# A change to a kernel

A Trainium2 kernel in Tile for eight cores. Each change is traced through the code before it is run; then its result is given, and at the end why.

## The inputs

From the reference program:

~~~python
kernel_name = 'mk_seq_preln_d2_jaxref_r4_a160ed'
~~~

The reference program's inputs, by name, type and shape, before any split over the cores:

~~~text
L0_attn_x: bfloat16 [2, 2048, 256]
L0_attn_Wqkv: bfloat16 [768, 256]
L0_attn_Wproj: bfloat16 [256, 256]
L0_attn_bproj: bfloat16 [256]
L0_ffn_gate_w: bfloat16 [8, 256]
L0_ffn_w1: bfloat16 [8, 256, 256]
L0_ffn_w3: bfloat16 [8, 256, 256]
L0_ffn_w2: bfloat16 [8, 256, 256]
L1_attn_Wq: bfloat16 [256, 256]
L1_attn_Wk: bfloat16 [256, 256]
L1_attn_Wv: bfloat16 [256, 256]
L1_attn_Wo: bfloat16 [256, 256]
L1_ffn_centroid: bfloat16 [8, 256]
L1_ffn_Wg: bfloat16 [8, 256, 684]
L1_ffn_bg: bfloat16 [8, 684]
L1_ffn_W1: bfloat16 [8, 256, 684]
L1_ffn_b1: bfloat16 [8, 684]
L1_ffn_W2: bfloat16 [8, 684, 256]
L1_ffn_b2: bfloat16 [8, 256]
~~~

## The kernel

This version passes the check below. Parts that the changes do not touch are left out, as marked.

~~~python
import math
import ml_dtypes
import numpy as np
from concourse import mybir
BF = mybir.dt.bfloat16
F32 = mybir.dt.float32
U32 = mybir.dt.uint32
AF = mybir.ActivationFunctionType
OP = mybir.AluOpType
AX = mybir.AxisListType
ALL = [list(range(8))]
CORES = ("core_a", "core_b", "hbm")
def input_shard_spec():
    return {
        "L0_attn_x": (None, CORES, None),
        "L0_ffn_w1": (CORES, None, None),
        "L0_ffn_w3": (CORES, None, None),
        "L0_ffn_w2": (CORES, None, None),
        "L1_attn_Wq": (CORES, None),
        "L1_attn_Wk": (CORES, None),
        "L1_attn_Wv": (CORES, None),
        "L1_attn_Wo": (CORES, None),
    }
def _consts():
    r = np.arange(128)
    ident = np.eye(128)
    same = (r[:, None] // 16) == (r[None, :] // 16)
# ... lines 28 to 34 left out
    iota = np.tile(np.arange(8.0)[None, :], (128, 1))
# ... lines 36 to 40 left out
def kernel(tc, ins, outs):
    nc = tc.nc
    V, S, G, T, Y = nc.vector, nc.scalar, nc.gpsimd, nc.tensor, nc.sync
# ... lines 44 to 48 left out
    with ExitStack() as es:
        cp = es.enter_context(tc.sbuf_pool(name="const", bufs=1))
        sp = es.enter_context(tc.sbuf_pool(name="small", bufs=3))
        wp = es.enter_context(tc.sbuf_pool(name="work0", bufs=1))
# ... lines 53 to 55 left out
        ET = mybir.EngineType
        es.enter_context(tc.manual_schedule(engines={ET.PE, ET.Activation, ET.DVE, ET.Pool}))
        rot = [0]
        def pm(shape, dt, name):
            rot[0] = (rot[0] + 1) % 3
            return px(shape, dt, name) if rot[0] == 2 else pg(shape, dt, name)
        def pg(shape, dt, name):
            return pp.tile(shape, dt, name=name, tag="gu", bufs=2)
        def px(shape, dt, name):
            return pp.tile(shape, dt, name=name, tag="x", bufs=1)
        def psc(shape, dt, name):
            return pp.tile(shape, dt, name=name, tag="sc", bufs=2)
        xin = l0.tile([128, 4, 256], BF, name="xin")
        Y.dma_start(out=xin[:], in_=ins["L0_attn_x"].rearrange("b (i p) d -> p (b i) d", p=128))
        cb = cp.tile([128, 264], BF, name="cb")
        S.dma_start(out=cb[:], in_=cb_d[:, :])
        rows = l0.tile([1, 256], BF, name="rows")
        S.dma_start(out=rows[:], in_=ins["L0_attn_bproj"][:].rearrange("(o d) -> o d", o=1))
        wl = l0.tile([128, 3, 2, 256], BF, name="wl")
        wqkv = l0.tile([128, 6, 256], BF, name="wqkv", tag="wqkv")
        cf = cp.tile([128, cf_np.shape[1]], F32, name="cf")
# ... lines 77 to 81 left out
        wa = l0.tile([128, 256], BF, name="wa")
        for m, nm in enumerate(("Wq", "Wk", "Wv", "Wo")):
            Y.dma_start(out=wa[32 * m:32 * m + 32, :], in_=ins["L1_attn_" + nm][:, :])
        wpr = l0.tile([128, 2, 256], BF, name="wpr")
        Y.dma_start(out=wpr[:], in_=ins["L0_attn_Wproj"].rearrange("(c p) d -> p c d", p=128))
        gc = cp.tile([16, 256], BF, name="gc")
        Y.dma_start(out=gc[0:8, :], in_=ins["L0_ffn_gate_w"][:, :])
        Y.dma_start(out=gc[8:16, :], in_=ins["L1_ffn_centroid"][:, :])
        brow = cp.tile([128, 128], BF, name="brow")
# ... lines 91 to 94 left out
        b2r = cp.tile([8, 256], BF, name="b2r")
# ... lines 96 to 106 left out
        onesb = cp.tile([1, 128], BF, name="onesb")
        V.memset(onesb[:], 1.0)
        vext = l0.tile([128, 4, 2, 129], BF, name="vext")
        V.memset(vext[:, :, :, 128:129], 1.0)
        vmes, kmes, kall, vall = [], [], [], []
        for b in range(2):
            vmes.append(cp.tile([128, 2, 16, 17], BF, name=f"vme{b}"))
            kmes.append([cp.tile([128, 256], BF, name=f"kme0{g}") for g in range(2)] if b == 0 else [cp.tile([128, 512], BF, name="kme1")])
            kall.append([cp.tile([128, 8, 256], BF, name=f"ka0{g}") for g in range(2)] if b == 0 else [cp.tile([128, 8, 512], BF, name="ka1")])
            vall.append(cp.tile([128, 8, 544], BF, name=f"va{b}"))
            V.memset(vmes[b][:, :, :, 16:17], 1.0)
        def keys(b, g):
            return kall[0][g][:] if b == 0 else kall[1][0][:].rearrange("p r (g t) -> p r g t", g=2)[:, :, g]
        wg = cp.tile([128, 2, 43 * 128], BF, name="wg")
        wu = cp.tile([128, 2, 43 * 128], BF, name="wu")
        def load_gu():
            for c in range(2):
                for w, nm in ((wg, "L1_ffn_Wg"), (wu, "L1_ffn_W1")):
                    for h in range(2):
                        Y.dma_start(out=w[:, c, h * 2736:(h + 1) * 2736].rearrange("p (e h) -> p e h", e=4),
                                    in_=ins[nm][4 * h:4 * h + 4, c * 128:(c + 1) * 128, :].rearrange("e p h -> p e h"))
        span = [(684 * e // 128, (684 * e + 683) // 128) for e in range(8)]
        need = [b // 4 for _, b in span]
        last_q = (43 - 1) // 4
        x1 = cp.tile([128, 4, 256], F32, name="x1")
        x2 = cp.tile([128, 4, 256], F32, name="x2")
        neglead, lead1 = cf[:, 181:182], cf[:, 182:183]
        EPS = 1e-6
        def ln(src, n, tag):
            st = sp.tile([128, n, 6], F32, name="st", tag="st" + tag)
            mv = sp.tile([128, n, 2], F32, name="mv", tag="mv" + tag)
            for t in range(n):
                V.bn_stats(st[:, t], src(t))
            for t in range(n):
                V.bn_aggr(mv[:, t], st[:, t])
            rs = sp.tile([128, n], F32, name="rs", tag="rs" + tag)
            ve = sp.tile([128, n], F32, name="ve", tag="ve" + tag)
            V.tensor_scalar(ve[:], mv[:, :, 1], 1e-5, None, op0=OP.add)
            G.tensor_tensor(rs[:], ve[:], eneg[:, :n], op=OP.pow)
            return mv, rs
        def pw(src, n, tag):
            o = sp.tile([128, n], F32, name="pw", tag="pw" + tag)
            G.tensor_tensor(o[:], src, epos[:, :n], op=OP.pow)
            return o
        def top2(lg, tag):
            m8 = sp.tile([128, 8], F32, name="m8", tag="m8" + tag)
            i8 = sp.tile([128, 8], U32, name="i8", tag="i8" + tag)
            f8 = sp.tile([128, 2], F32, name="f8", tag="f8" + tag)
            V.max(m8[:], lg)
            V.max_index(i8[:], m8[:], lg)
            V.tensor_copy(f8[:], i8[:, 0:2])
            return m8, f8
        def weights(dst, f8, th, half):
            w01 = sp.tile([128, 2], F32, name="w01", tag="w01")
            V.tensor_scalar(w01[:, 0:1], th[:], 0.5 * half, 0.5 * half, op0=OP.mult, op1=OP.add)
            V.tensor_scalar(w01[:, 1:2], th[:], -0.5 * half, 0.5 * half, op0=OP.mult, op1=OP.add)
            t1 = sp.tile([128, 8], F32, name="t1", tag="t1")
            t2 = sp.tile([128, 8], F32, name="t2", tag="t2")
            V.tensor_scalar(t1[:], iota8, f8[:, 0:1], w01[:, 0:1], op0=OP.is_equal, op1=OP.mult)
            V.tensor_scalar(t2[:], iota8, f8[:, 1:2], w01[:, 1:2], op0=OP.is_equal, op1=OP.mult)
            V.tensor_add(dst, t1[:], t2[:])
        def bcast(dst, src):
            with tc.collective(replica_groups=ALL, shared_outs=[dst[:]], sems=1) as cc:
                (r0,) = cc.sems
                n = cc.remote_dma_broadcast_einops(dst[:], src, remote_sem=r0, repeat="R p f -> S p R f")
                cc.wait_inc(r0, n, acquire=[dst[:]])
        wqkvT = l0.tile([128, 2, 768], BF, name="wqkvT")
        xnTs = [l0.tile([128, 2, 256], BF, name=f"xnT{b}") for b in range(2)]
        wmA = l0.tile([128, 1024], BF, name="wmA")
        wmB = l0.tile([128, 768], BF, name="wmB")
        wallA = cp.tile([128, 8, 1024], BF, name="wallA", tag="wallA")
        wallB = cp.tile([128, 8, 768], BF, name="wallB", tag="wallB")
# ... lines 179 to 186 left out
        xn = l0.tile([128, 4, 256], BF, name="xn")
# ... lines 188 to 206 left out
        phk = l0.tile([128, 4, 256], BF, name="phk")
        kvs = l0.tile([128, 4, 17], F32, name="kvs")
        kva = l0.tile([128, 8, 68], F32, name="kva")
# ... lines 210 to 217 left out
        qT = l0.tile([128, 2, 512], BF, name="qT")
        eq = l0.tile([128, 2, 512], BF, name="eq", tag="wqkv")
# ... lines 220 to 226 left out
        for b in range(2):
            kvp = kvps[b]
            ek = l0.tile([128, 2, 256], BF, name="ek", bufs=2)
# ... lines 230 to 234 left out
        for b in range(2):
# ... lines 236 to 240 left out
            km = l0.tile([128, 2, 8, 16], BF, name="km", bufs=2)
# ... lines 242 to 252 left out
        bbs = l0.tile([128, 256], BF, name="bbs")
# ... lines 254 to 266 left out
        wprT = l0.tile([128, 2, 256], BF, name="wprT")
# ... lines 268 to 272 left out
        gcT = cp.tile([128, 2, 16], BF, name="gcT")
# ... lines 274 to 277 left out
        kvr = l0.tile([128, 4, 17], F32, name="kvr")
        V.tensor_reduce(kvr[:].rearrange("p a b -> p (a b)"), kva[:].rearrange("p r f -> p f r"), axis=AX.X, op=OP.add)
        kvbd = l0.tile([128, 4, 8, 17], BF, name="kvbd")
# ... lines 281 to 283 left out
        def out0(b):
# ... lines 285 to 291 left out
            den = sp.tile([128, 2, 16], F32, name="den")
            V.tensor_scalar(den[:], o17[:, :, :, 16], 1e-6, None, op0=OP.add)
            V.reciprocal(den[:], den[:])
            oa = l0.tile([128, 2, 16, 16], BF, name="oa", bufs=2)
# ... lines 296 to 302 left out
            oT = l0.tile([128, 2, 2, 128], BF, name="oT", bufs=2)
# ... lines 304 to 306 left out
            for i in range(2):
                for c in range(2):
                    T.matmul(pj[:, i], oT[:, i, c], wprT[:, c], start=(c == 0), stop=(c == 1))
            V.tensor_add(x1[:, 2 * b:2 * b + 2], pj[:], x1[:, 2 * b:2 * b + 2])
            yield
        we0 = cp.tile([128, 4, 8], F32, name="we0")
        x2Ts = {}
        def moe0_head(b):
            mv, rs = ln(lambda t: x1[:, 2 * b + t], 2, "b")
            yield
            xms = []
            for i in range(2):
                xm = wp.tile([128, 256], BF, name="xm", bufs=2)
                xms.append(xm)
                V.tensor_scalar(xm[:], x1[:, 2 * b + i], mv[:, i, 0:1], rs[:, i:i + 1], op0=OP.subtract, op1=OP.mult)
            yield
            x2T = wp.tile([128, 2, 256], BF, name="x2T", bufs=2)
            x2Ts[b] = x2T
            tpm = pm([128, 2, 256], BF, "tpm")
            for i in range(2):
                for c in range(2):
                    T.transpose(tpm[:, c, i * 128:(i + 1) * 128], xms[i][:, c * 128:(c + 1) * 128], ident)
            S.copy(x2T[:], tpm[:])
            yield
        def moe0_route(b):
# ... lines 332 to 338 left out
            m8 = sp.tile([128, 2, 8], F32, name="rm8")
            i8 = sp.tile([128, 2, 8], U32, name="ri8")
            f8 = sp.tile([128, 2, 2], F32, name="rf8")
            dif = sp.tile([128, 2], F32, name="rdif")
# ... lines 343 to 349 left out
            th = sp.tile([128, 2], F32, name="rth")
            S.activation(th[:], dif[:], AF.Tanh, scale=0.5)
            yield
            w = sp.tile([128, 2, 2], F32, name="rw")
            V.tensor_scalar(w[:, 0], th[:], 0.5 * half, 0.5 * half, op0=OP.mult, op1=OP.add)
            V.tensor_scalar(w[:, 1], th[:], -0.5 * half, 0.5 * half, op0=OP.mult, op1=OP.add)
            tk = sp.tile([128, 2, 2, 8], F32, name="rtk")
# ... lines 357 to 361 left out
        def moe0_gu(b, e, defer=False):
# ... lines 363 to 368 left out
            sg = l0.tile([128, 2, 256], BF, name="sg", bufs=2)
            S.activation(sg[:], gu[:, 0], AF.Silu)
            def product():
                hh = wp.tile([128, 2, 256], BF, name="hh", bufs=3)
                V.tensor_mul(hh[:], sg[:], gu[:, 1])
                return hh
            return product if defer else product()
        def moe0_dn(b, e, hh, alloc):
            dp = alloc([128, 2, 256], F32, "dp")
            for i in range(2):
                for f in range(2):
                    T.matmul(dp[:, i], hh[:, f, i * 128:(i + 1) * 128], wallB[:, e, f * 256:(f + 1) * 256], start=(f == 0), stop=(f == 1))
            if alloc is not px and (b == 1 or e < 6):
                ys = l0.tile([128, 2, 256], BF, name="ys", bufs=2)
                for i in range(2):
                    S.mul(ys[:, i], dp[:, i], we0[:, 2 * b + i, e:e + 1])
                G.tensor_add(x1[:, 2 * b:2 * b + 2], x1[:, 2 * b:2 * b + 2], ys[:])
                return
            for i in range(2):
                t = 2 * b + i
                V.scalar_tensor_tensor(x1[:, t], dp[:, i], we0[:, t, e:e + 1], x1[:, t], op0=OP.mult, op1=OP.add)
        EARLY = 3
        def moe0_late(b):
            x2T = x2Ts[b]
            prev = None
            for e in range(EARLY, 8):
                gu = []
                for k in range(2):
                    gp = pg([128, 2, 256], F32, "g0")
                    for f in range(2):
                        for c in range(2):
                            T.matmul(gp[:, f], wallA[:, e, k * 512 + c * 256 + f * 128:k * 512 + c * 256 + f * 128 + 128], x2T[:, c], start=(c == 0), stop=(c == 1))
                    gu.append(gp)
                    if k == 0:
                        th = wp.tile([128, 2, 256], BF, name="th0", bufs=2)
                        S.activation(th[:], gp[:], AF.Tanh, scale=0.5)
                        yield
                ga = wp.tile([128, 2, 256], BF, name="ga0", bufs=2)
                V.scalar_tensor_tensor(ga[:], th[:], 1.0, gu[0][:], op0=OP.add, op1=OP.mult)
                hh = wp.tile([128, 2, 256], BF, name="hh", bufs=3)
                V.scalar_tensor_tensor(hh[:], ga[:], 0.5, gu[1][:], op0=OP.mult, op1=OP.mult)
                if prev is not None:
                    moe0_dn(b, e - 1, prev, px)
                prev = hh
                yield
            yield
            moe0_dn(b, 7, prev, px)
            yield
        waT = cp.tile([128, 2, 4, 256], BF, name="waT")
        qpad = cp.tile([128, 2, 2, 4, 256], BF, name="qpad")
        qss = []
        qwait = [False]
        def prep(b):
            st = sp.tile([128, 2, 6], F32, name="pst")
            mv = sp.tile([128, 2, 2], F32, name="pmv")
            for i in range(2):
                V.bn_stats(st[:, i], x1[:, 2 * b + i])
            for i in range(2):
                V.bn_aggr(mv[:, i], st[:, i])
            rs = sp.tile([128, 2], F32, name="prs")
            V.tensor_scalar(rs[:], mv[:, :, 1], 1e-5, None, op0=OP.add)
# ... lines 430 to 432 left out
            spt = wp.tile([128, 2, 256], F32, name="spt", bufs=1)
            ss = sp.tile([128, 2], F32, name="ss")
            sqj = wp.tile([128, 256], BF, name="sqj", bufs=1)
# ... lines 436 to 443 left out
            rt3 = sp.tile([128, 3, 2], F32, name="rt3")
# ... lines 445 to 452 left out
            z = sp.tile([128, 2], F32, name="z")
            w_ = sp.tile([128, 2], F32, name="w_")
            V.tensor_scalar(z[:], rt3[:, 0], 1.0 + EPS, None, op0=OP.max)
            V.tensor_add(w_[:], z[:], rt3[:, 1])
            lnw = sp.tile([128, 2], F32, name="lnw")
            d0 = sp.tile([128, 2], F32, name="d0")
            dn = sp.tile([128, 2], F32, name="dn")
# ... lines 460 to 466 left out
            fv = sp.tile([128, 2], F32, name="fv")
            V.scalar_tensor_tensor(fv[:], lnw[:], 0.001, dn[:], op0=OP.max, op1=OP.mult)
            vb = wp.tile([128, 2, 256], BF, name="vb")
# ... lines 470 to 473 left out
            vT = wp.tile([128, 2, 256], BF, name="vT")
# ... lines 475 to 480 left out
            def projmm(which):
                pr = pm([128, 2, 256], F32, "pr")
                for g in range(2):
                    for c in range(2):
                        T.matmul(pr[:, g], waT[:, c, which, g * 128:(g + 1) * 128], vT[:, c], start=(c == 0), stop=(c == 1))
                return pr
            def proj(which, pr=None):
                cl = wp.tile([128, 2, 256], BF, name="cl", bufs=2)
                pr = pr or projmm(which)
                V.tensor_scalar(cl[:], pr[:], lo5, hi5, op0=OP.max, op1=OP.min)
                sq = wp.tile([128, 2, 256], BF, name="sq", bufs=2)
                V.tensor_mul(sq[:], cl[:], cl[:])
                return cl, sq
            def vproj():
                vp = pm([128, 2, 256], F32, "vp")
                for i in range(2):
                    for c in range(2):
                        T.matmul(vp[:, i], vT[:, c, i * 128:(i + 1) * 128], waT[:, c, 2], start=(c == 0), stop=(c == 1))
                return vp
            def vfin(vp, cpy):
                cpy(vmes[b][:, :, :, 0:16], vp[:].rearrange("p i (h m) -> p i h m", h=16))
                bcast(vall[b], vmes[b][:].rearrange("p a b c -> p (a b c)"))
            qs = wp.tile([128, 2, 256], BF, name="qs", bufs=2)
            qss.append(qs)
            if b == 0:
                def mm(dst, which, g):
                    for c in range(2):
                        T.matmul(dst, waT[:, c, which, g * 128:(g + 1) * 128], vT[:, c], start=(c == 0), stop=(c == 1))
                def clip(pr, shape, tags):
                    cl = wp.tile(shape, BF, name="clh", tag=tags[0], bufs=2)
                    V.tensor_scalar(cl[:], pr[:], lo5, hi5, op0=OP.max, op1=OP.min)
                    sq = wp.tile(shape, BF, name="sqh", tag=tags[1], bufs=2)
                    return cl, sq
                def lead(sq, shape, alloc, tag):
                    sm = alloc(shape, F32, "sm")
                    T.matmul(sm[:], bsum, sq[:], start=True, stop=True)
                    x0 = wp.tile(shape, BF, name="x0h", tag=tag, bufs=2)
                    S.activation(x0[:], sm[:], AF.Sqrt, bias=xb1)
                    return x0
                def kfin(g, x0, cl):
                    V.scalar_tensor_tensor(kmes[0][g][:], x0, neglead, cl, op0=OP.mult, op1=OP.add)
                    bcast(kall[0][g], kmes[0][g][:])
                def qfin(g, x0, cl):
                    V.scalar_tensor_tensor(qs[:, g], x0, lead1, cl, op0=OP.mult, op1=OP.add)
                    for p_ in range(4):
                        V.tensor_scalar(qpad[:, 0, g, p_], qs[:, g], par[p_], None, op0=OP.mult)
# ... lines 527 to 546 left out
                qfin(1, xx[:, 1], c1[:, 1])
                return
            xe = wp.tile([128, 2, 2, 8, 16], BF, name="xe", bufs=1)
            V.memset(xe[:], 0.0)
            def roots(sq, sign):
                sm = px([128, 2, 2, 8], F32, "smt")
                for i in range(2):
                    for g in range(2):
                        T.matmul(sm[:, i, g], sq[:, g, i * 128:(i + 1) * 128], hsum, start=True, stop=True)
                yield
                sr = sp.tile([128, 32], F32, name="sr")
                V.tensor_scalar(sr[:], sm[:].rearrange("p a b c -> p (a b c)"), 1.0 + EPS, None, op0=OP.add)
                yield
                for k in range(4):
                    G.tensor_tensor(sr[:, 8 * k:8 * k + 8], sr[:, 8 * k:8 * k + 8], epos[:, 0:1].to_broadcast([128, 8]), op=OP.pow)
                    yield
                    if sign > 0:
                        yield
                yield
                V.tensor_scalar(xe[:, :, :, :, 0], sr[:].rearrange("p (a b c) -> p a b c", a=2, b=2), sign, None, op0=OP.mult)
                yield
                xt = px([128, 2, 256], BF, "xt")
                for i in range(2):
                    for g in range(2):
                        T.transpose(xt[:, g, i * 128:(i + 1) * 128], xe[:, i, g].rearrange("p h m -> p (h m)"), ident)
                roots_out.append(xt)
            roots_out = []
            clk, sqk = proj(1)
            yield
            vp = vproj()
            yield
            vfin(vp, V.tensor_copy)
            yield
            clq, sqq = proj(0)
            yield
            yield from roots(sqk, -1.0)
            V.tensor_add(kmes[1][0][:].rearrange("p (a b) -> p a b", a=2), roots_out[0][:], clk[:])
            bcast(kall[1][0], kmes[1][0][:])
            qwait[0] = True
            yield
            qwait[0] = False
            yield from roots(sqq, 1.0)
            V.tensor_add(qs[:], roots_out[1][:], clq[:])
            yield
            for p_ in range(4):
                V.tensor_scalar(qpad[:, b, :, p_], qs[:], par[p_], None, op0=OP.mult)
            yield
        def drain(it):
            for _ in it:
                pass
        def chain(*its):
            for it in its:
                yield from it
        bcol = cp.tile([128, 2, 43], BF, name="bcol")
        bcolf = cp.tile([128, 2, 43], F32, name="bcolf")
        csqb = cp.tile([128, 8], F32, name="csqb")
        def late_consts():
            tpb = pm([128, 128], BF, "tpb")
            T.transpose(tpb[:], brow[:], ident)
            yield
            V.tensor_scalar(bcol[:, 0], tpb[:, 0:43], 0.5, None, op0=OP.mult)
            V.tensor_copy(bcol[:, 1], tpb[:, 64:64 + 43])
            for k in range(2):
                V.tensor_copy(bcolf[:, k], tpb[:, 64 * k:64 * k + 43])
            csq = sp.tile([16, 1], F32, name="csq")
            cj = wp.tile([16, 256], BF, name="cj")
            V.scalar_tensor_tensor(cj[:], gc[:], 1.0, gc[:], op0=OP.mult, op1=OP.mult, accum_out=csq[:])
            cdg = sp.tile([16, 16], F32, name="cdg")
            V.tensor_scalar(cdg[:], id16, csq[:], None, op0=OP.mult)
            yield
            cq_p = pm([128, 16], F32, "cq_p")
            T.matmul(cq_p[:], onesf[0:16, :], cdg[:], start=True, stop=True)
            yield
            V.tensor_copy(csqb[:], cq_p[:, 8:16])
            yield
        def idle(n):
            for _ in range(n):
                yield
        def wat_copies():
            wat = wallB[:, :, 512:768].rearrange("p r (c m e) -> p c m r e", c=2, m=4)
            for c in range(2):
                for m in range(4):
                    G.tensor_copy(waT[:, c, m].rearrange("p (r e) -> p r e", r=8), wat[:, c, m])
                yield
        o0, o1, h0 = out0(0), out0(1), moe0_head(0)
        h1 = moe0_head(1)
        for it in (o0, o1, o0, o0, o1, o0, o1, h0, o1, h0, h0, h1):
            next(it)
        drain(wat_copies())
# ... lines 636 to 647 left out
        for k, _ in enumerate(p0):
# ... lines 649 to 661 left out
        def load_wd():
            for h, es_ in enumerate(((0, 1, 3, 4), (2, 5, 6, 7))):
                n = sum(span[e][1] - span[e][0] + 1 for e in es_)
                wd = cp.tile([128, n, 256], BF, name=f"wd{h}", tag=("wallB", "wallA")[h])
                base, edges = 0, set()
                for e in es_:
                    j0, j1 = span[e]
                    wds[e] = (wd, base)
                    if 684 * e > 128 * j0:
                        edges.add(base)
                    edges.add(base + j1 - j0)
                    base += j1 - j0 + 1
                for k in sorted(edges):
                    V.memset(wd[:, k], 0.0)
                yield
                for e in es_:
                    j0, j1 = span[e]
                    k, w = wds[e][1], ins["L1_ffn_W2"][e]
                    r0 = 0
                    if 684 * e > 128 * j0:
                        r0 = 128 * (j0 + 1) - 684 * e
                        Y.dma_start(out=wd[128 - r0:128, k], in_=w[0:r0])
                        k += 1
                    m = (684 - r0) // 128
                    Y.dma_start(out=wd[:, k:k + m], in_=w[r0:r0 + 128 * m].rearrange("(c p) d -> p c d", p=128))
                    if r0 + 128 * m < 684:
                        Y.dma_start(out=wd[0:684 - r0 - 128 * m, k + m], in_=w[r0 + 128 * m:684])
            yield
        def gate_gu():
            V.memset(wg[:, :, 5472:5504], 0.0)
            V.memset(wu[:, :, 5472:5504], 0.0)
            for w in (wg, wu):
                for c in range(2):
                    for h in range(2):
                        V.tensor_copy(w[0:1, c, h * 2736:h * 2736 + 1], vall[0][0:1, 0, 0:1])
            load_gu()
        cond = []
        def flag():
            mx = sp.tile([128, 5], F32, name="mx")
            for k, kt in enumerate(kmes[0] + kmes[1]):
                V.tensor_reduce(mx[:, k:k + 1], kt[:], axis=AX.X, op=OP.min)
                yield from idle(3)
            for b in range(2):
                V.tensor_reduce(mx[:, 3 + b:4 + b], qss[b][:].rearrange("p a b -> p (a b)"), axis=AX.X, op=OP.max)
                yield from idle(3)
            m2 = sp.tile([128, 2], F32, name="m2")
            V.tensor_reduce(m2[:, 0:1], mx[:, 0:3], axis=AX.X, op=OP.min)
            V.tensor_reduce(m2[:, 1:2], mx[:, 3:5], axis=AX.X, op=OP.max)
            fl = cp.tile([128, 8, 2], F32, name="fl")
            bcast(fl, m2[:])
            for _ in range(5):
                yield
            fm = sp.tile([128, 2], BF, name="fm")
            V.tensor_reduce(fm[:, 0:1], fl[:, :, 0], axis=AX.X, op=OP.min)
            V.tensor_reduce(fm[:, 1:2], fl[:, :, 1], axis=AX.X, op=OP.max)
            yield
            ft = px([1, 2, 128], BF, "ft")
            for k in range(2):
                T.transpose(ft[:, k], fm[:, k:k + 1], ident)
            f2_ = sp.tile([1, 2], F32, name="f2_")
            V.tensor_reduce(f2_[:, 0:1], ft[:, 0], axis=AX.X, op=OP.min)
            V.tensor_reduce(f2_[:, 1:2], ft[:, 1], axis=AX.X, op=OP.max)
            V.tensor_scalar(f2_[:, 0:1], f2_[:, 0:1], -1.0, f2_[:, 1:2], op0=OP.mult, op1=OP.mult)
            V.tensor_scalar(f2_[:, 0:1], f2_[:, 0:1], 80.0, None, op0=OP.is_gt)
            bad = cp.tile([1, 1], mybir.dt.int32, name="bad")
            V.tensor_copy(bad[:], f2_[:, 0:1])
            yield
            yield
            cond.append(nc.values_load(bad[0:1, 0:1], min_val=0, max_val=1))
            yield
        steps = [(blk, g, r, c) for blk in range(4) for g in range(2) for r in range(8) for c in range(2)]
        scs, pts, avs, osb = {}, {}, {}, {}
        def emit_scores(s):
            blk, g, r, c = steps[s]
            b, i = blk // 2, blk % 2
            kk = keys(b, g)
            sc = psc([128, 2, 4, 128], F32, "scr")
            for j in range(2):
                T.matmul(sc[:, j], kk[64 * j:64 * j + 64, r, c * 128:(c + 1) * 128],
                         qpad[64 * j:64 * j + 64, b, g, :, i * 128:(i + 1) * 128], start=True, stop=True)
            scs[s] = sc
        def emit_exp(s):
            pt = wq.tile([128, 2, 4, 128], BF, name="pt", bufs=3 + 2)
            S.activation(pt[:].rearrange("p a b c -> p (a b c)"), scs.pop(s)[:].rearrange("p a b c -> p (a b c)"), AF.Exp, scale=0.25)
            pts[s] = pt
        def emit_av(s):
            blk, g, r, c = steps[s]
            first = s % 32 == 0
            last = s % 32 == 31
            if first:
                avs[blk] = pp.tile([128, 16, 17], F32, name="av", tag="av", bufs=1)
            av = avs[blk]
            vv = vall[blk // 2][:].rearrange("p r (c h m) -> p r c h m", c=2, h=16)
            pt = pts.pop(s)
            for j in range(2):
                for p_ in range(4):
                    h = 8 * g + 4 * j + p_
                    T.matmul(av[:, h], pt[:, j, p_], vv[:, r, c, h], start=first, stop=(r == 7 and c == 1), skip_group_check=True)
                    first = False
            if last:
                rec = sp.tile([128, 16], F32, name="rec")
                V.reciprocal(rec[:], av[:, :, 16])
                o_sb = wq.tile([128, 16, 16], BF, name="o_sb")
                V.tensor_mul(o_sb[:], av[:, :, 0:16], rec[:].unsqueeze(2).to_broadcast([128, 16, 16]))
                osb[blk] = o_sb
        info = {}
        def pro(t, gap=1, last=False):
# ... lines 769 to 773 left out
            oT = wq.tile([128, 2, 128], BF, name="oT2", bufs=1)
# ... lines 775 to 779 left out
            o2s = wq.tile([128, 256], F32, name="o2s", bufs=1)
            V.tensor_copy(o2s[:], o2[:])
            junk = wq.tile([128, 256], F32, name="junk", bufs=1)
            n2 = sp.tile([128, 1], F32, name="n2")
# ... lines 784 to 786 left out
            ex = sp.tile([128, 1], F32, name="ex")
# ... lines 788 to 790 left out
            ri = sp.tile([128, 2], F32, name="ri")
# ... lines 792 to 795 left out
            sh = sp.tile([128, 1], F32, name="sh")
# ... lines 797 to 799 left out
            s2 = sp.tile([128, 1], F32, name="s2")
# ... lines 801 to 810 left out
            xm = wq.tile([128, 256], BF, name="xm2", bufs=1)
# ... lines 812 to 816 left out
            x3T = wq.tile([128, 2, 128], BF, name="x3T")
            V.tensor_copy(x3T[:], tp[:])
            x3h = x3T
            if not last:
                x3h = wq.tile([128, 2, 128], BF, name="x3h")
                V.tensor_scalar(x3h[:], tp[:], 0.5, None, op0=OP.mult)
            xf = wq.tile([128, 256], F32, name="xf2", bufs=1)
            V.tensor_scalar(xf[:], x2[:, t], mv[:, 0, 0:1], rs[:, 0:1], op0=OP.subtract, op1=OP.mult)
            xsq = sp.tile([128, 1], F32, name="xsq")
            V.scalar_tensor_tensor(junk[:], xf[:], 1.0, xf[:], op0=OP.mult, op1=OP.mult, accum_out=xsq[:])
            we = sp.tile([128, 8], F32, name="we1")
# ... lines 828 to 832 left out
            d2 = sp.tile([128, 8], F32, name="d2")
# ... lines 834 to 839 left out
            dif = sp.tile([128, 1], F32, name="dif2")
            V.tensor_sub(dif[:], ds[:, 0:1], ds[:, 1:2])
            yield
            th = sp.tile([128, 1], F32, name="th")
# ... lines 844 to 846 left out
            web = sp.tile([128, 8], BF, name="web")
            V.tensor_copy(web[:], we[:])
            yield
            wtp = px([8, 128], BF, "wtp")
            T.transpose(wtp[:], web[:], ident)
            weT = sp.tile([8, 128], BF, name="weT")
            V.tensor_copy(weT[:], wtp[:])
            yield
            bp = px([128, 256], F32, "bp")
            T.matmul(bp[:], weT[:], b2r[:], start=True, stop=True)
            V.tensor_add(x2[:, t], bp[:], x2[:, t])
            yield
        def chunks(q):
            return range(4 * q, min(4 * q + 4, 43))
        def gmm(dst, w, q, xT):
            for k, j in enumerate(chunks(q)):
                for c in range(2):
                    T.matmul(dst[:, k], w[:, c, 128 * j:128 * j + 128], xT[:, c], start=(c == 0), stop=(c == 1))
        def pav(shape, dt, name):
            return pp.tile(shape, dt, name=name, tag="av", bufs=1)
        def down_mm(e, st, alloc):
            dp = alloc([128, 256], F32, "dp1")
            wd, base = wds[e]
            j0, j1 = span[e]
            for j in range(j0, j1 + 1):
                T.matmul(dp[:], st[j // 4][:, j % 4], wd[:, base + j - j0], start=(j == j0), stop=(j == j1))
            return dp
        def down_add(t, e, dp):
            we = info[t][2]
            if e == 7:
                yms[t] = wq.tile([128, 256], BF, name="ym")
            V.scalar_tensor_tensor(yms[t][:] if e == 7 else x2[:, t], dp[:], we[:, e:e + 1], x2[:, t], op0=OP.mult, op1=OP.add)
        yms = {}
        def store(t):
            ym = yms[t]
            ya = wq.tile([128, 8, 256], BF, name="ya", bufs=1)
            bcast(ya, ym[:])
            ob = out[t // 2].rearrange("(r i p) d -> i p r d", r=8, i=2)
            Y.dma_start(out=ob[t % 2], in_=ya[:])
        f2 = "p a b -> p (a b)"
        use_act = [False]
        def moe1(t):
            x3h, x3T, we, _ = info[t]
            raw, st = {}, {}
            def gate(q, mul):
                gb, th, ub = raw.pop(q)
                n = len(chunks(q))
                ga = wq.tile([128, 4, 128], BF, name="ga1")
                V.scalar_tensor_tensor(ga[:, :n].rearrange(f2), th[:, :n].rearrange(f2), 1.0, gb[:, :n].rearrange(f2), op0=OP.add, op1=OP.mult)
                hh = wq.tile([128, 4, 128], BF, name="hh1", bufs=5)
                mul(hh[:, :n], ga[:, :n], ub[:, :n])
                st[q] = hh
            for h in range(2 * last_q + 6):
                q = h // 2
                if q <= last_q:
                    n, j = len(chunks(q)), 4 * q
                if h % 2 == 0:
                    if use_act[0] and q <= last_q:
                        gate(q - 1, V.tensor_mul)
                        yield from moe1_tail(t, q, st)
                        return
                    if q <= last_q:
                        gp = pg([128, 4, 128], F32, "gp1")
                        gmm(gp, wg, q, x3h)
                        gb = wq.tile([128, 4, 128], BF, name="gb1")
                        V.tensor_add(gb[:, :n], gp[:, :n], bcol[:, 0, j:j + n].unsqueeze(2).to_broadcast([128, n, 128]))
                    if 1 <= q <= last_q + 1:
                        gate(q - 1, G.tensor_mul)
                elif q <= last_q:
                    up = pg([128, 4, 128], F32, "up1")
                    gmm(up, wu, q, x3T)
                    ub = wq.tile([128, 4, 128], BF, name="ub1")
                    V.tensor_add(ub[:, :n], up[:, :n], bcol[:, 1, j:j + n].unsqueeze(2).to_broadcast([128, n, 128]))
                    th = wq.tile([128, 4, 128], BF, name="th1")
                    S.activation(th[:, :n], gb[:, :n], AF.Tanh)
                    raw[q] = (gb, th, ub)
                for e in range(8):
                    if 2 * need[e] + 5 == h:
                        down_add(t, e, down_mm(e, st, px))
                yield
            store(t)
            yield
        rot3 = [0]
        full = [False]
        held, adds = [], []
        def flush(keep=0):
            while adds:
                down_add(*adds.pop())
            while len(held) > keep:
                st, p_, u_, sgs = held.pop(0)
                if not isinstance(sgs, list):
                    n = len(chunks(p_))
                    hh = wq.tile([128, 4, 128], BF, name="hh1", bufs=5)
                    V.tensor_mul(hh[:, :n], sgs[:, :n], u_[:, :n])
                    st[p_] = hh
                    continue
                hh = wq.tile([128, 4, 128], BF, name="hh2", bufs=6)
                for k, j in enumerate(chunks(p_)):
                    V.scalar_tensor_tensor(hh[:, k], u_[:, k], bcolf[:, 1, j:j + 1], sgs[k][:], op0=OP.add, op1=OP.mult)
                st[p_] = hh
        def moe1_tail(t, q0=0, st=None):
            x3h, x3T, we, gs = info[t]
            st = {} if st is None else st
            rest_of = q0 > 0
            todo = [e for e in range(8) if 2 * need[e] + 5 >= 2 * q0]
            for q in range(q0, last_q + (4 if rest_of else 3)):
                nxt = None
                if q <= last_q:
                    rot3[0] += 1
                    if rot3[0] % 3 == 0:
                        g_, u_ = pg([128, 4, 128], F32, "gt1")[:], pg([128, 4, 128], F32, "ut1")[:]
                    else:
                        gu = psc([128, 2, 4, 128], F32, "gu1")
                        g_, u_ = gu[:, 0], gu[:, 1]
                    gmm(g_, wg, q, x3h)
                    gmm(u_, wu, q, x3T)
                    if rest_of and not full[0]:
                        flush(1)
                        sg = wq.tile([128, 4, 128], BF, name="sg4", tag="th1")
                        ub = wq.tile([128, 4, 128], BF, name="ub4", tag="ub1")
                        for k, j in enumerate(chunks(q)):
                            S.activation(sg[:, k], g_[:, k], AF.Silu, bias=bcolf[:, 0, j:j + 1], scale=gs)
                        for k, j in enumerate(chunks(q)):
                            S.activation(ub[:, k], u_[:, k], AF.Identity, bias=bcolf[:, 1, j:j + 1])
                        nxt = (st, q, ub, sg)
                    sgs = []
                    for k, j in enumerate(chunks(q) if nxt is None else ()):
                        sg = wq.tile([128, 128], BF, name="sg1", tag=("th1", "gb1", "ub1", "ga1")[k])
                        S.activation(sg[:], g_[:, k], AF.Silu, bias=bcolf[:, 0, j:j + 1], scale=gs)
                        sgs.append(sg)
                    nxt = nxt or (st, q, u_, sgs)
                flush(0 if nxt is None or not rest_of else 1)
                if nxt:
                    held.append(nxt)
                while not full[0] == 1 and todo and need[todo[0]] + (3 if rest_of else 2) <= q:
                    while adds:
                        down_add(*adds.pop())
                    e = todo.pop(0)
                    adds.append((t, e, down_mm(e, st, pav)))
                yield
            flush()
            store(t)
            yield
        N = len(steps)
        sideA = chain(moe0_late(1), prep(1), flag())
        sideB = chain(load_wd(), late_consts())
        pros, moes = [], []
        emit_scores(0)
        for s in range(N):
# ... lines 996 to 1000 left out
            if s >= 2 and not (qwait[0] and s < 48):
                next(sideA, None)
            if s >= 20:
                next(sideB, None)
            if s >= 32 and s % 32 == 3 + 1:
                t = s // 32 - 1
                pros.append((t, pro(t)))
            for t, p in pros:
                next(p, None)
                if t in info and len(moes) <= t:
                    moes.append(moe1(t))
            if s % (8 if s < 64 else 4):
                for m in moes:
                    if next(m, 0) != 0:
                        break
            if s >= 3:
                emit_av(s - 3)
        for s in range(N - 3, N):
            emit_av(s)
        use_act[0] = True
        rest = chain(*moes)
        p = pro(3, 0, True)
        next(rest, None)
        next(p)
        npro = 1
        while 3 not in info:
            next(p)
            npro += 1
            if npro <= 5:
                full[0] = npro == 5
                next(rest, None)
        full[0] = 2
        next(p)
        pace = [2, 2, 1, 1]
        for q, _ in enumerate(moe1_tail(3)):
# ... lines 1036 to 1042 left out
        def exact(t):
            b, i = t // 2, t % 2
            mx = wq.tile([128, 16, 4], F32, name="mxs")
            mq = wq.tile([128, 16], BF, name="mq")
# ... lines 1047 to 1055 left out
            nm = wq.tile([16, 16, 128], BF, name="nm")
            V.tensor_mul(nm[:], tp[:].unsqueeze(1).to_broadcast([16, 16, 128]), id16.unsqueeze(2).to_broadcast([16, 16, 128]))
            mb = wq.tile([128, 16, 128], BF, name="mb")
# ... lines 1059 to 1070 left out
        with tc.If(cond[0] != 0):
            with tc.sbuf_pool(name="work2", bufs=1) as wq:
                on16 = wq.tile([16, 128], BF, name="on16")
# ... lines 1074 to 1078 left out
~~~

## The check

Each version is built for the chip and then run in the instruction-level simulator with its race detector on. The run must end, and the outputs must be finite and agree with the reference within bounds. A version can fail by a data race, a semaphore race, a deadlock, NaN or inf, wrong values, a read of memory that it has not written, or a refusal by the build. The simulator fills memory that was never written with NaN and refuses most reads of bytes that still belong to an earlier tile. Tile gives a tile its slot at its first write; tiles of one tag take their slots in the order in which the code first writes them, while other ready work may be reordered; a deadlock over slots is found when the kernel is built.

## Change 1, to the kernel above

~~~diff
--- before.py
+++ after.py
@@ -310,7 +310,7 @@
             V.tensor_add(x1[:, 2 * b:2 * b + 2], pj[:], x1[:, 2 * b:2 * b + 2])
             yield
         we0 = cp.tile([128, 4, 8], F32, name="we0")
-        x2Ts = {}
+        x2Ts = {"late": False}
         def moe0_head(b):
             mv, rs = ln(lambda t: x1[:, 2 * b + t], 2, "b")
             yield
@@ -388,31 +388,49 @@
                 t = 2 * b + i
                 V.scalar_tensor_tensor(x1[:, t], dp[:, i], we0[:, t, e:e + 1], x1[:, t], op0=OP.mult, op1=OP.add)
         EARLY = 3
+        lk = {"x": None, "g": None}
         def moe0_late(b):
             x2T = x2Ts[b]
+            def dn(e, hh):
+                lk["x"] = "A"
+                dp = px([128, 2, 256], F32, "dp")
+                for i in range(2):
+                    for f in range(2):
+                        T.matmul(dp[:, i], hh[:, f, i * 128:(i + 1) * 128], wallB[:, e, f * 256:(f + 1) * 256], start=(f == 0), stop=(f == 1))
+                    yield 262
+                lk["x"] = None
+                for i in range(2):
+                    t = 2 * b + i
+                    V.scalar_tensor_tensor(x1[:, t], dp[:, i], we0[:, t, e:e + 1], x1[:, t], op0=OP.mult, op1=OP.add)
             prev = None
             for e in range(EARLY, 8):
                 gu = []
+                lk["g"] = "A"
                 for k in range(2):
                     gp = pg([128, 2, 256], F32, "g0")
                     for f in range(2):
                         for c in range(2):
                             T.matmul(gp[:, f], wallA[:, e, k * 512 + c * 256 + f * 128:k * 512 + c * 256 + f * 128 + 128], x2T[:, c], start=(c == 0), stop=(c == 1))
+                        if f == 0:
+                            yield 262
                     gu.append(gp)
                     if k == 0:
                         th = wp.tile([128, 2, 256], BF, name="th0", bufs=2)
                         S.activation(th[:], gp[:], AF.Tanh, scale=0.5)
-                        yield
-                ga = wp.tile([128, 2, 256], BF, name="ga0", bufs=2)
-                V.scalar_tensor_tensor(ga[:], th[:], 1.0, gu[0][:], op0=OP.add, op1=OP.mult)
-                hh = wp.tile([128, 2, 256], BF, name="hh", bufs=3)
-                V.scalar_tensor_tensor(hh[:], ga[:], 0.5, gu[1][:], op0=OP.mult, op1=OP.mult)
+                    else:
+                        ga = wp.tile([128, 2, 256], BF, name="ga0", bufs=2)
+                        V.scalar_tensor_tensor(ga[:], th[:], 1.0, gu[0][:], op0=OP.add, op1=OP.mult)
+                        hh = wp.tile([128, 2, 256], BF, name="hh", bufs=3)
+                        V.scalar_tensor_tensor(hh[:], ga[:], 0.5, gu[1][:], op0=OP.mult, op1=OP.mult)
+                        lk["g"] = None
+                    yield 262
                 if prev is not None:
-                    moe0_dn(b, e - 1, prev, px)
+                    yield from dn(e - 1, prev)
                 prev = hh
-                yield
-            yield
-            moe0_dn(b, 7, prev, px)
+            yield
+            yield
+            yield from dn(7, prev)
+            x2Ts["late"] = True
             yield
         waT = cp.tile([128, 2, 4, 256], BF, name="waT")
         qpad = cp.tile([128, 2, 2, 4, 256], BF, name="qpad")
@@ -549,6 +567,7 @@
             xe = wp.tile([128, 2, 2, 8, 16], BF, name="xe", bufs=1)
             V.memset(xe[:], 0.0)
             def roots(sq, sign):
+                lk["x"] = "A"
                 sm = px([128, 2, 2, 8], F32, "smt")
                 for i in range(2):
                     for g in range(2):
@@ -556,6 +575,7 @@
                 yield
                 sr = sp.tile([128, 32], F32, name="sr")
                 V.tensor_scalar(sr[:], sm[:].rearrange("p a b c -> p (a b c)"), 1.0 + EPS, None, op0=OP.add)
+                lk["x"] = None
                 yield
                 for k in range(4):
                     G.tensor_tensor(sr[:, 8 * k:8 * k + 8], sr[:, 8 * k:8 * k + 8], epos[:, 0:1].to_broadcast([128, 8]), op=OP.pow)
@@ -573,9 +593,11 @@
             roots_out = []
             clk, sqk = proj(1)
             yield
+            lk["x"] = lk["g"] = "A"
             vp = vproj()
             yield
             vfin(vp, V.tensor_copy)
+            lk["x"] = lk["g"] = None
             yield
             clq, sqq = proj(0)
             yield
@@ -601,6 +623,7 @@
         bcolf = cp.tile([128, 2, 43], F32, name="bcolf")
         csqb = cp.tile([128, 8], F32, name="csqb")
         def late_consts():
+            lk["x"] = lk["g"] = "B"
             tpb = pm([128, 128], BF, "tpb")
             T.transpose(tpb[:], brow[:], ident)
             yield
@@ -608,16 +631,19 @@
             V.tensor_copy(bcol[:, 1], tpb[:, 64:64 + 43])
             for k in range(2):
                 V.tensor_copy(bcolf[:, k], tpb[:, 64 * k:64 * k + 43])
+            lk["x"] = lk["g"] = None
             csq = sp.tile([16, 1], F32, name="csq")
             cj = wp.tile([16, 256], BF, name="cj")
             V.scalar_tensor_tensor(cj[:], gc[:], 1.0, gc[:], op0=OP.mult, op1=OP.mult, accum_out=csq[:])
             cdg = sp.tile([16, 16], F32, name="cdg")
             V.tensor_scalar(cdg[:], id16, csq[:], None, op0=OP.mult)
             yield
+            lk["x"] = lk["g"] = "B"
             cq_p = pm([128, 16], F32, "cq_p")
             T.matmul(cq_p[:], onesf[0:16, :], cdg[:], start=True, stop=True)
             yield
             V.tensor_copy(csqb[:], cq_p[:, 8:16])
+            lk["x"] = lk["g"] = None
             yield
         def idle(n):
             for _ in range(n):
@@ -858,19 +884,25 @@
             yield
         def chunks(q):
             return range(4 * q, min(4 * q + 4, 43))
-        def gmm(dst, w, q, xT):
+        def gmm(dst, w, q, xT, ks=(0, 1, 2, 3)):
             for k, j in enumerate(chunks(q)):
+                if k not in ks:
+                    continue
                 for c in range(2):
                     T.matmul(dst[:, k], w[:, c, 128 * j:128 * j + 128], xT[:, c], start=(c == 0), stop=(c == 1))
         def pav(shape, dt, name):
             return pp.tile(shape, dt, name=name, tag="av", bufs=1)
         def down_mm(e, st, alloc):
+            return [dp for _, dp in down_part(e, st, alloc)][-1]
+        def down_part(e, st, alloc):
             dp = alloc([128, 256], F32, "dp1")
             wd, base = wds[e]
             j0, j1 = span[e]
             for j in range(j0, j1 + 1):
                 T.matmul(dp[:], st[j // 4][:, j % 4], wd[:, base + j - j0], start=(j == j0), stop=(j == j1))
-            return dp
+                if j == j0 + 2:
+                    yield 393, dp
+            yield 131 * (j1 - j0 - 2), dp
         def down_add(t, e, dp):
             we = info[t][2]
             if e == 7:
@@ -906,27 +938,49 @@
                         yield from moe1_tail(t, q, st)
                         return
                     if q <= last_q:
+                        while lk["g"] is not None:
+                            yield
+                        lk["g"] = "M"
                         gp = pg([128, 4, 128], F32, "gp1")
-                        gmm(gp, wg, q, x3h)
+                        gmm(gp, wg, q, x3h, (0, 1))
+                        yield 264
+                        gmm(gp, wg, q, x3h, (2, 3))
                         gb = wq.tile([128, 4, 128], BF, name="gb1")
+                        lk["g"] = None
                         V.tensor_add(gb[:, :n], gp[:, :n], bcol[:, 0, j:j + n].unsqueeze(2).to_broadcast([128, n, 128]))
                     if 1 <= q <= last_q + 1:
                         gate(q - 1, G.tensor_mul)
+                    if q <= last_q:
+                        yield 132 * (n - 2)
                 elif q <= last_q:
+                    while lk["g"] is not None:
+                        yield
+                    lk["g"] = "M"
                     up = pg([128, 4, 128], F32, "up1")
-                    gmm(up, wu, q, x3T)
+                    gmm(up, wu, q, x3T, (0, 1))
+                    yield 264
+                    gmm(up, wu, q, x3T, (2, 3))
                     ub = wq.tile([128, 4, 128], BF, name="ub1")
+                    lk["g"] = None
                     V.tensor_add(ub[:, :n], up[:, :n], bcol[:, 1, j:j + n].unsqueeze(2).to_broadcast([128, n, 128]))
                     th = wq.tile([128, 4, 128], BF, name="th1")
                     S.activation(th[:, :n], gb[:, :n], AF.Tanh)
                     raw[q] = (gb, th, ub)
+                    yield 132 * (n - 2)
                 for e in range(8):
                     if 2 * need[e] + 5 == h:
-                        down_add(t, e, down_mm(e, st, px))
-                yield
+                        while lk["x"] is not None:
+                            yield
+                        lk["x"] = "M"
+                        for c, dp in down_part(e, st, px):
+                            yield c
+                        down_add(t, e, dp)
+                        lk["x"] = None
+            yield
             store(t)
             yield
         rot3 = [0]
+        entered = [False]
         full = [False]
         held, adds = [], []
         def flush(keep=0):
@@ -946,6 +1000,7 @@
                 st[p_] = hh
         def moe1_tail(t, q0=0, st=None):
             x3h, x3T, we, gs = info[t]
+            entered[0] = True
             st = {} if st is None else st
             rest_of = q0 > 0
             todo = [e for e in range(8) if 2 * need[e] + 5 >= 2 * q0]
@@ -991,6 +1046,28 @@
         sideA = chain(moe0_late(1), prep(1), flag())
         sideB = chain(load_wd(), late_consts())
         pros, moes = [], []
+        ended = set()
+        def step_(key, it):
+            try:
+                return next(it)
+            except StopIteration:
+                ended.add(key)
+        def free(me, banks="xg"):
+            return all(lk[k] in (None, me) for k in banks)
+        def advance(key, it, credit, must=""):
+            while credit > 0 or any(lk[k] == key for k in must):
+                c = step_(key, it)
+                if c is None:
+                    break
+                credit -= c
+            return credit
+        def all_moes():
+            for t in range(3):
+                while t not in info:
+                    yield
+                yield from moe1(t)
+        rest = all_moes()
+        ca = cm = 0
         emit_scores(0)
         for s in range(N):
             if s + 1 < N:
@@ -999,26 +1076,25 @@
             if s == 4:
                 gate_gu()
             if s >= 2 and not (qwait[0] and s < 48):
-                next(sideA, None)
-            if s >= 20:
-                next(sideB, None)
+                if free("A"):
+                    ca = advance("A", sideA, min(ca, 0) + 450)
+            if s >= 20 and x2Ts["late"] and free("B"):
+                step_("B", sideB)
             if s >= 32 and s % 32 == 3 + 1:
                 t = s // 32 - 1
                 pros.append((t, pro(t)))
             for t, p in pros:
-                next(p, None)
-                if t in info and len(moes) <= t:
-                    moes.append(moe1(t))
-            if s % (8 if s < 64 else 4):
-                for m in moes:
-                    if next(m, 0) != 0:
-                        break
+                if t not in ended and free("P", "x"):
+                    step_(t, p)
+            busy = any(t not in ended for t, _ in pros)
+            cm = advance("M", rest, min(cm, 0) + 540, ("x" if busy else "") + ("" if "A" in ended else "xg"))
             if s >= 3:
                 emit_av(s - 3)
         for s in range(N - 3, N):
             emit_av(s)
         use_act[0] = True
-        rest = chain(*moes)
+        while not entered[0]:
+            next(rest)
         p = pro(3, 0, True)
         next(rest, None)
         next(p)
~~~

### Trace

1. Hunks in order.
   - `x2Ts` gains key `"late"`.
   - `moe0_late` gets `lk`, a local `dn` (tag "x"), mid-tile yields carrying costs, and sets `x2Ts["late"]` at its end.
   - `roots`, `prep` and `late_consts` set and clear `lk["x"]`, `lk["g"]`.
   - `gmm` gains `ks`; `down_mm` becomes a wrapper over generator `down_part`.
   - `moe1` splits `gp1`/`up1` (tag "gu", bufs 2) and `dp1` (tag "x", bufs 1) over yields, under `lk`.
   - `moe1_tail` sets `entered`.
   - The driver gets `step_`, `free`, `advance`, `all_moes`, credits 450 and 540, and a new post-loop start.
   No semaphore, shape or operand dtype changes.

2. Can a PSUM slot be requested while its holder still has later accesses? PE, ACT, DVE and Pool are manually scheduled, so program order decides. "x" has one slot; a second "x" tile first written between the halves of `dn` would make PE wait on its own later matmuls. `dn` sets `lk["x"] = "A"` before `px` and clears it after its last matmul; the two `V.scalar_tensor_tensor` readers follow in the same step. Entry is guarded by `free("A")`, which needs both banks None or "A", and nobody else runs inside `advance`. Pros ask `free("P", "x")`, B asks both, M loops on `while lk["x"] is not None: yield`. No foreign "x" tile fits between.

3. Same for "gu". A takes both slots (k=0 and k=1), with `lk["g"]` held from the first to the `hh` product. M waits before `gp1` and `up1`. M's own tile is complete when `lk["g"] = None`, with the reader `V.tensor_add` next. Closed by those lines.

4. Can M stop holding a lock and starve A or a pro? `advance("M", ...)` continues while `lk[k] == key for k in must`, with "xg" until A ended, and "x" while a pro is busy. It breaks on None, so does M yield None while holding? Under "g" it yields 264; under "x" it yields 393 and then `131 * (j1 - j0 - 2)`. Spans are 0-5, 5-10, 10-16, 16-21, 21-26, 26-32, 32-37, 37-42, so that is 393 or 524. The yields after release are 264, or 132 for the last chunk (n=3). Never None, never zero.

5. Locks across A's other holds: `vproj` sets both before `pm`, and clears after `vfin` reads. `roots` clears after `sr` reads `sm`. `xt` and its `V.tensor_add` reader lie in one step, since `roots` ends without a yield. `late_consts` clears only after the last `tpb` reads, and again after `csqb`. Other hidden lines of `prep` may hold a `pm` tile over a yield; they are not printed.

6. When may B overwrite wallA/wallB? `load_wd` first writes a tile of tag "wallB", then "wallA", so it is safe once every `moe0_late(1)` matmul is already in program order. Run A: 28 units of 262 = 7336 come first. Credit is 450 per s from s=2: after 16 trips the threshold is 7200, and 27 units = 7074 is short, so unit 28 runs at s=17. s=18 and s=19 are the None yields, s=20 runs both halves of `dn(7)`, s=21 sets `"late"`. B was free from s=20 before; now `x2Ts["late"]` holds it to s=21, after the last wallB read. The flag would open early only if the unprinted part called `moe0_late(0)`. `moe0_dn` treats `b == 1 or e < 6` on its non-px path, which suggests b=0 runs all its experts there.

7. Is `bcol`/`csqb` written before `pro`/`moe1` reads? B steps: s=21, 22, 23 for `load_wd`, 24 `tpb`, 25 copies, 26 `cq_p`, 27 `csqb`. `pro(0)` starts at s=36 at the earliest. Closed.

8. Is `qpad[:, 1]` written before `emit_scores(64)`, issued at the top of s=63? Prep starts at s=22, against 14 before. A is blocked at s=25 and s=27 by B. With h hidden yields before `proj(1)`, the `qwait` yield is step h+13, at s = h+36. From s=48: sm 48, sr 49, eight pow/idle steps 50-57, 58, xe 59, `qs` 60, `qpad` 61. M cannot block these, by step 4, and B has ended. So one step of slack, needing h ≤ 12. Six hidden segments of 36 lines hold those yields; about eight to ten is plausible, but the number is not printed.

9. Does M reach `moe1(2)` in the loop? After it, `use_act` is True, and entering at h=0 would call `gate(-1)` and fail on `raw.pop(-1)`. Per t: gate/up 10·1056 + 792 = 11352, down 50 chunks·131 = 6550, sum 17902. At 540: after 33 trips the threshold is 17820, and the last 393 unit begins at 17509, so it runs in trip 33; trips 34 and 35 are the two None yields. So 35 trips each, and `moe1(2)` starts at s = 36+P+d+70, P being pro's steps to `info` and d its blocked steps (1 to 3). It needs P+d ≤ 21. The old pacing needed 54 steps before the third `moe1`, with 48 available from s=64 on, so P was at most about 20 there, and `info[2]` from s=100 also needs P ≤ 27. Probably met; part of `pro` is left out.

10. Post-loop: `while not entered[0]: next(rest)` runs M on, past the up half if it stands in a gate half, and enters `moe1_tail` at an even h with q ≥ 1. Locks are None there, since "x" clears after the down loop and "g" before the `V.tensor_add`. Downs fall on odd h (`2 * need[e] + 5`), so `todo` with `>= 2 * q0` takes exactly the rest. `pro(3)` then meets no held "x".

11. Are split accumulation groups sound? In `down_part` the group `start=(j == j0)` to `stop=(j == j1)` now has other PE work between. The Trainium skill says `first_mm` clears bits over the whole bank; a foreign group in that bank would break it, but PSUM tiles are padded to a bank and "x" is locked. `gmm` and `dn` yield only between complete c-groups.

12. Are new reads defined? `dp` is bound by the `for c, dp` loop before `down_add`; `down_mm` returns the last pair's `dp`. `rest`, `lk` and `entered` are bound before use.

13. Weighing: the riskiest new access is the split "x" tile in `dn` and `down_part`, closed by `free` and M's `must`. The remaining risks are the two margins of steps 8 and 9, a read of unwritten `qpad` first and a build error second; neither follows from printed lines. The forecast is a pass.

Verdict before the run: it passes the check (chance of passing: 70 in 100).

### Result

The version passed the check.

## Why change 1 passed

A near version deadlocked:

~~~text
concourse.bass_interp.DeadlockException: Deadlock detected!
Tile o2_1590 (needed by I-1591, InstMatmult from kernel.py::791) is waiting for a slot of tag 'x' of pool 'ps' (bufs=1); all of that tag's slots are held by smt_1585.
If the tiles on a line above must be live at the same time, raise bufs= for their tag or give some of them another tag.
Core 0, ins I-1592, InstMatmult from kernel.py::791 deadlocked waiting for instruction I-1591, InstMatmult from kernel.py::791 to start in instruction I-1592
Core 0, ins I-1594, InstTensorCopy from kernel.py::793 deadlocked waiting for instruction I-1592, InstMatmult from kernel.py::791 to complete in instruction I-1594
[cut]
~~~

From that version to this one (the hunks that bear on the fault; 15 others are left out):

~~~diff
--- before.py
+++ after.py
@@ -562,4 +568,5 @@
             V.memset(xe[:], 0.0)
             def roots(sq, sign):
+                lk["x"] = "A"
                 sm = px([128, 2, 2, 8], F32, "smt")
                 for i in range(2):
@@ -569,4 +576,5 @@
                 sr = sp.tile([128, 32], F32, name="sr")
                 V.tensor_scalar(sr[:], sm[:].rearrange("p a b c -> p (a b c)"), 1.0 + EPS, None, op0=OP.add)
+                lk["x"] = None
                 yield
                 for k in range(4):
@@ -1021,7 +1047,15 @@
         sideB = chain(load_wd(), late_consts())
         pros, moes = [], []
-        def advance(it, credit):
-            while credit > 0:
-                c = next(it, None)
+        ended = set()
+        def step_(key, it):
+            try:
+                return next(it)
+            except StopIteration:
+                ended.add(key)
+        def free(me, banks="xg"):
+            return all(lk[k] in (None, me) for k in banks)
+        def advance(key, it, credit, must=""):
+            while credit > 0 or any(lk[k] == key for k in must):
+                c = step_(key, it)
                 if c is None:
                     break
@@ -1043,13 +1077,16 @@
                 gate_gu()
             if s >= 2 and not (qwait[0] and s < 48):
-                ca = advance(sideA, min(ca, 0) + 450)
-            if s >= 20:
-                next(sideB, None)
+                if free("A"):
+                    ca = advance("A", sideA, min(ca, 0) + 450)
+            if s >= 20 and x2Ts["late"] and free("B"):
+                step_("B", sideB)
             if s >= 32 and s % 32 == 3 + 1:
                 t = s // 32 - 1
                 pros.append((t, pro(t)))
             for t, p in pros:
-                next(p, None)
-            cm = advance(rest, min(cm, 0) + 540)
+                if t not in ended and free("P", "x"):
+                    step_(t, p)
+            busy = any(t not in ended for t, _ in pros)
+            cm = advance("M", rest, min(cm, 0) + 540, ("x" if busy else "") + ("" if "A" in ended else "xg"))
             if s >= 3:
                 emit_av(s - 3)
~~~

The weak place is tag "x", which has one slot. `roots` writes `smt` with `px`, yields, and reads it with `V.tensor_scalar(sr[:], ...)` only on A's next step. A pro stepped in between can ask for another "x" tile.

The near version did that: `o2_1590` waits for tag 'x', "all of that tag's slots are held by smt_1585". I-1594, the copy into `o2s`, waits on the `o2` matmul I-1592. The matmul is on line 791 and the copy on line 793, with only the `o2s` tile call between them, so both belong to one step of the pro. The `sr` read that would free the slot comes on A's next step, so it is written behind that copy in DVE's program order. Which `roots` call it was is not shown either.

The cure is `lk["x"] = "A"` before `px`, `lk["x"] = None` after the `sr` read, and `if t not in ended and free("P", "x")` before a pro is stepped. A pro may run only once `smt`'s reader is already in DVE's order. The near version called `next(p, None)` unconditionally.

The rule is from code and message: under `manual_schedule` the written order holds, so the last reader of a one-slot tile must not be written, on its engine, behind work that waits for the next tile of that tag. The kernel before the change has the same open `smt`. It has no lock, so its fixed pacing, one `next(sideA, None)` and one `next(p, None)` per trip, must have avoided the deadlock; the left-out lines of `pro` do not let this be checked.

On a chip. No chip run of this version is shown, and a pass in the simulator leaves that open.

The trace in hindsight. The forecast was right. Steps 2 and 5 decided it: pros ask `free("P", "x")`, and `roots` "clears after `sr` reads `sm`". Step 13 ranked the `dn`/`down_part` split as riskiest; the near run broke on `smt` against `o2`.

Step 9 is false at "`moe1(2)` starts at s = 36+P+d+70". Unblocked, step 1 of `pro` would run at s=36, so step P would fall at 35+P, giving 35+P+d+70 with the blocked steps and P+d ≤ 22. By the same slip its bound "P ≤ 27" for `info[2]` should be 28. Its "35 trips each" becomes 34 when a pro is busy, as `must` carries M past its last held "x".

The other counts hold: 28 units, late at s=21, 17902, qpad at s=61. The pass settles the doubts of steps 5, 8 and 9, which rested on left-out lines. Step 6 guessed at `moe0_late(0)`. Two small slips change nothing: in step 5 it is `prep` that sets the locks before it calls `vproj`, and in step 11 the groups of `dn` run over `f`, not `c`.

To carry over. When interleaved generators share a one-slot tag under manual scheduling and their pacing changes, list every tile still unread at a yield and check that no other generator can write a tile of that tag before that tile's reader is written, here by testing a lock.
